# Reworked load and store loop of the sync queue in `mix_block`

A Trainium2 kernel in raw Bass, reviewed for correctness before it was run.

## The reference

~~~python
import numpy as np
import jax
import jax.numpy as jnp
def _softmax(x, axis=-1):
    return jax.nn.softmax(x, axis=axis)
def _gelu(x):
    return jax.nn.gelu(x, approximate=True)
def _silu(x):
    return jax.nn.silu(x)
def _sigmoid(x):
    return jax.nn.sigmoid(x)
def _layernorm(x, axis=-1, eps=1e-05):
    m = jnp.mean(x, axis=axis, keepdims=True)
    v = jnp.var(x, axis=axis, keepdims=True)
    return (x - m) / jnp.sqrt(v + eps)
def _scatter_add(tgt, idx, src, axis=0):
    return tgt.at[idx].add(src)
def _segment_sum(src, seg, n):
    return jax.ops.segment_sum(src, seg, n)
kernel_name = 'mk_prb_d2_jaxref_r4_dcc29a'
def setup_inputs(seed: int=0):
    np.random.seed(seed)
    _w = jnp.asarray
    def _L0_attn_setup():
        import jax, jax.numpy as jnp
        import numpy as np
        NUM_HEADS = 16
        def _rope_tables(seq_len, head_dim, dtype):
            pos = jnp.arange(seq_len, dtype=jnp.float32)
            inv = jnp.power(10000.0, -2.0 * jnp.arange(head_dim // 2, dtype=jnp.float32) / head_dim)
            ang = pos[:, None] * inv[None, :]
            cos = jnp.repeat(jnp.cos(ang), 2, axis=-1).astype(dtype)
            sin = jnp.repeat(jnp.sin(ang), 2, axis=-1).astype(dtype)
            return (cos[None, None], sin[None, None])
        def _rotate_half_interleaved(x):
            x2 = jnp.stack([-x[..., 1::2], x[..., ::2]], axis=-1)
            return x2.reshape(x.shape)
        key = jax.random.key(seed)
        k0, k1, k2, k3 = jax.random.split(key, 4)
        B, N, C = (2, 512, 256)
        s = 1.0 / np.sqrt(C)
        return {'x': jax.random.normal(k0, (B, N, C), dtype=jnp.float32), 'Wq': jax.random.normal(k1, (C, C), dtype=jnp.float32) * s, 'Wk': jax.random.normal(k2, (C, C), dtype=jnp.float32) * s, 'Wv': jax.random.normal(k3, (C, C), dtype=jnp.float32) * s}
    _L0_attn_in = _L0_attn_setup()
    def _L0_ffn_setup():
        import jax, jax.numpy as jnp
        import numpy as np
        CAPACITY_FACTOR = 1.25
        key = jax.random.key(seed)
        k1, k2, k3, k4 = jax.random.split(key, 4)
        B, S, D, E, H = (2, 512, 256, 16, 1024)
        inputs = jax.random.normal(k1, (B, S, D), dtype=jnp.float32)
        gate_w = jax.random.normal(k2, (E, D), dtype=jnp.float32) / np.float32(np.sqrt(D))
        w1 = jax.random.normal(k3, (E, D, H), dtype=jnp.float32) / np.float32(np.sqrt(D))
        w2 = jax.random.normal(k4, (E, H, D), dtype=jnp.float32) / np.float32(np.sqrt(H))
        return {'inputs': inputs, 'gate_w': gate_w, 'w1': w1, 'w2': w2}
    _L0_ffn_in = _L0_ffn_setup()
    def _L1_attn_setup():
        import jax, jax.numpy as jnp
        import numpy as np
        D_MODEL = 256
        D_STATE = 16
        D_CONV = 4
        EXPAND = 2
        D_INNER = EXPAND * D_MODEL
        DT_RANK = D_MODEL // 16
        BATCH, SEQLEN = (2, 256)
        def _mamba_fwd(hidden_states, in_proj_w, conv1d_w, conv1d_b, x_proj_w, dt_proj_w, dt_proj_b, A_log, D_param, out_proj_w):
            Bsz, L, _ = hidden_states.shape
            xz = jnp.einsum('bld,ed->ble', hidden_states, in_proj_w)
            x, z = jnp.split(xz, 2, axis=-1)
            xc = jnp.transpose(x, (0, 2, 1))
            kern = conv1d_w[:, None, :]
            conv = jax.lax.conv_general_dilated(xc, kern, window_strides=(1,), padding=[(D_CONV - 1, 0)], dimension_numbers=('NCH', 'OIH', 'NCH'), feature_group_count=D_INNER)
            u = jax.nn.silu(conv + conv1d_b[None, :, None])
            ut = jnp.transpose(u, (0, 2, 1))
            x_dbl = jnp.einsum('bld,rd->blr', ut, x_proj_w)
            dt_low = x_dbl[..., :DT_RANK]
            B_var = x_dbl[..., DT_RANK:DT_RANK + D_STATE]
            C_var = x_dbl[..., DT_RANK + D_STATE:]
            delta = jax.nn.softplus(jnp.einsum('blr,dr->bld', dt_low, dt_proj_w) + dt_proj_b)
            A = -jnp.exp(A_log)
            dA = jnp.exp(delta[..., None] * A)
            dBu = delta[..., None] * B_var[:, :, None, :] * ut[..., None]
            def step(h, inp):
                da, dbu, c = inp
                h = da * h + dbu
                y = jnp.einsum('bdn,bn->bd', h, c)
                return (h, y)
            h0 = jnp.zeros((Bsz, D_INNER, D_STATE), dtype=hidden_states.dtype)
            _, ys = jax.lax.scan(step, h0, (jnp.moveaxis(dA, 1, 0), jnp.moveaxis(dBu, 1, 0), jnp.moveaxis(C_var, 1, 0)))
            y = jnp.moveaxis(ys, 0, 1)
            y = y + ut * D_param
            out_z = y * jax.nn.silu(z)
            return jnp.einsum('bld,ed->ble', out_z, out_proj_w)
        key = jax.random.key(seed)
        ks = jax.random.split(key, 9)
        f32 = jnp.float32
        hidden_states = jax.random.normal(ks[0], (BATCH, SEQLEN, D_MODEL), dtype=f32)
        in_proj_w = jax.random.normal(ks[1], (2 * D_INNER, D_MODEL), dtype=f32) * D_MODEL ** (-0.5)
        conv1d_w = jax.random.normal(ks[2], (D_INNER, D_CONV), dtype=f32) * D_CONV ** (-0.5)
        conv1d_b = jax.random.normal(ks[3], (D_INNER,), dtype=f32) * 0.1
        x_proj_w = jax.random.normal(ks[4], (DT_RANK + 2 * D_STATE, D_INNER), dtype=f32) * D_INNER ** (-0.5)
        dt_std = DT_RANK ** (-0.5)
        dt_proj_w = jax.random.uniform(ks[5], (D_INNER, DT_RANK), dtype=f32, minval=-dt_std, maxval=dt_std)
        dt_proj_b = jax.random.normal(ks[6], (D_INNER,), dtype=f32) * 0.1
        A_log = jnp.log(jnp.tile(jnp.arange(1, D_STATE + 1, dtype=f32), (D_INNER, 1)))
        D_param = jnp.ones((D_INNER,), dtype=f32)
        out_proj_w = jax.random.normal(ks[7], (D_MODEL, D_INNER), dtype=f32) * D_INNER ** (-0.5)
        return dict(hidden_states=hidden_states, in_proj_w=in_proj_w, conv1d_w=conv1d_w, conv1d_b=conv1d_b, x_proj_w=x_proj_w, dt_proj_w=dt_proj_w, dt_proj_b=dt_proj_b, A_log=A_log, D_param=D_param, out_proj_w=out_proj_w)
    _L1_attn_in = _L1_attn_setup()
    def _L1_ffn_setup():
        import jax, jax.numpy as jnp
        import numpy as np
        BLOCK_SIZE = 32
        FP6_E2M3_MAX = 7.5
        def _build_fp6_e2m3_grid():
            vals = set()
            for bits in range(64):
                s = bits >> 5 & 1
                e = bits >> 3 & 3
                m = bits & 7
                v = m / 8.0 if e == 0 else (1.0 + m / 8.0) * 2.0 ** (e - 1)
                vals.add(-v if s else v)
            return np.array(sorted(vals), dtype=np.float32)
        _GRID = jnp.asarray(_build_fp6_e2m3_grid())
        def _nearest_on_grid(x, grid):
            idx = jnp.clip(jnp.searchsorted(grid, x), 0, grid.shape[0] - 1)
            idx_lo = jnp.maximum(idx - 1, 0)
            v_hi = grid[idx]
            v_lo = grid[idx_lo]
            return jnp.where(jnp.abs(x - v_lo) <= jnp.abs(x - v_hi), v_lo, v_hi)
        def _mx_quantize(t, eps=1e-30):
            rows, K = t.shape
            blocks = t.reshape(rows, K // BLOCK_SIZE, BLOCK_SIZE)
            scales = jnp.maximum(jnp.max(jnp.abs(blocks), axis=-1) / FP6_E2M3_MAX, eps)
            q = _nearest_on_grid(blocks / scales[..., None], _GRID)
            return (q, scales)
        key = jax.random.key(seed)
        k1, k2, k3 = jax.random.split(key, 3)
        x = jax.random.normal(k1, (8, 2048, 256), dtype=jnp.float32)
        weight = jax.random.normal(k2, (256, 256), dtype=jnp.float32) * 0.02
        bias = jax.random.normal(k3, (256,), dtype=jnp.float32) * 0.02
        return {'x': x, 'weight': weight, 'bias': bias}
    _L1_ffn_in = _L1_ffn_setup()
    _d = {'L0_attn_x': _L0_attn_in['x'], 'L0_attn_Wq': _L0_attn_in['Wq'], 'L0_attn_Wk': _L0_attn_in['Wk'], 'L0_attn_Wv': _L0_attn_in['Wv'], 'L0_ffn_gate_w': _L0_ffn_in['gate_w'], 'L0_ffn_w1': _L0_ffn_in['w1'], 'L0_ffn_w2': _L0_ffn_in['w2'], 'L1_attn_in_proj_w': _L1_attn_in['in_proj_w'], 'L1_attn_conv1d_w': _L1_attn_in['conv1d_w'], 'L1_attn_conv1d_b': _L1_attn_in['conv1d_b'], 'L1_attn_x_proj_w': _L1_attn_in['x_proj_w'], 'L1_attn_dt_proj_w': _L1_attn_in['dt_proj_w'], 'L1_attn_dt_proj_b': _L1_attn_in['dt_proj_b'], 'L1_attn_A_log': _L1_attn_in['A_log'], 'L1_attn_D_param': _L1_attn_in['D_param'], 'L1_attn_out_proj_w': _L1_attn_in['out_proj_w'], 'L1_ffn_weight': _L1_ffn_in['weight'], 'L1_ffn_bias': _L1_ffn_in['bias']}
    _x0 = _d['L0_attn_x']
    _d['L0_attn_x'] = jax.random.normal(jax.random.fold_in(jax.random.key(seed), 1), (8, 512, 256), dtype=_x0.dtype)
    del _x0
    return _d
def reference(L0_attn_x, L0_attn_Wq, L0_attn_Wk, L0_attn_Wv, L0_ffn_gate_w, L0_ffn_w1, L0_ffn_w2, L1_attn_in_proj_w, L1_attn_conv1d_w, L1_attn_conv1d_b, L1_attn_x_proj_w, L1_attn_dt_proj_w, L1_attn_dt_proj_b, L1_attn_A_log, L1_attn_D_param, L1_attn_out_proj_w, L1_ffn_weight, L1_ffn_bias):
    def _L0_attn_ref(x, Wq, Wk, Wv):
        import jax, jax.numpy as jnp
        import numpy as np
        NUM_HEADS = 16
        def _rope_tables(seq_len, head_dim, dtype):
            pos = jnp.arange(seq_len, dtype=jnp.float32)
            inv = jnp.power(10000.0, -2.0 * jnp.arange(head_dim // 2, dtype=jnp.float32) / head_dim)
            ang = pos[:, None] * inv[None, :]
            cos = jnp.repeat(jnp.cos(ang), 2, axis=-1).astype(dtype)
            sin = jnp.repeat(jnp.sin(ang), 2, axis=-1).astype(dtype)
            return (cos[None, None], sin[None, None])
        def _rotate_half_interleaved(x):
            x2 = jnp.stack([-x[..., 1::2], x[..., ::2]], axis=-1)
            return x2.reshape(x.shape)
        B, N, C = x.shape
        H = NUM_HEADS
        D = C // H
        scale = D ** (-0.5)
        def heads(y):
            return y.reshape(B, N, H, D).transpose(0, 2, 1, 3)
        q = heads(x @ Wq.T)
        k = heads(x @ Wk.T)
        v = heads(x @ Wv.T)
        cos, sin = _rope_tables(N, D, x.dtype)
        q = q * cos + _rotate_half_interleaved(q) * sin
        k = k * cos + _rotate_half_interleaved(k) * sin
        attn = jnp.einsum('bhnd,bhmd->bhnm', q, k) * scale
        attn = jax.nn.softmax(attn, axis=-1)
        out = jnp.einsum('bhnm,bhmd->bhnd', attn, v)
        return out.transpose(0, 2, 1, 3).reshape(B, N, C)
    def _L0_ffn_ref(inputs, gate_w, w1, w2):
        import jax, jax.numpy as jnp
        import numpy as np
        CAPACITY_FACTOR = 1.25
        orig_shape = inputs.shape
        D = orig_shape[-1]
        tokens = inputs.reshape(-1, D)
        T = tokens.shape[0]
        E = gate_w.shape[0]
        C = int(CAPACITY_FACTOR * T / E)
        logits = tokens @ gate_w.T
        probs = jax.nn.softmax(logits, axis=-1)
        expert_idx = jnp.argmax(probs, axis=-1)
        mask = jax.nn.one_hot(expert_idx, E, dtype=jnp.int32)
        locations = jnp.cumsum(mask, axis=0) - 1
        mask = mask * (locations < C)
        loc_oh = jax.nn.one_hot(locations, C, dtype=probs.dtype)
        sec_mask = mask[:, :, None].astype(probs.dtype) * loc_oh
        combine_weights = probs[:, :, None] * sec_mask
        dispatch = jnp.einsum('tec,td->ecd', sec_mask, tokens)
        h = jax.nn.relu(jnp.einsum('ecd,edh->ech', dispatch, w1))
        expert_out = jnp.einsum('ech,ehd->ecd', h, w2)
        ans = jnp.einsum('tec,ecd->td', combine_weights, expert_out)
        return ans.reshape(orig_shape)
    def _L1_attn_ref(hidden_states, in_proj_w, conv1d_w, conv1d_b, x_proj_w, dt_proj_w, dt_proj_b, A_log, D_param, out_proj_w):
        import jax, jax.numpy as jnp
        import numpy as np
        D_MODEL = 256
        D_STATE = 16
        D_CONV = 4
        EXPAND = 2
        D_INNER = EXPAND * D_MODEL
        DT_RANK = D_MODEL // 16
        BATCH, SEQLEN = (2, 256)
        def _mamba_fwd(hidden_states, in_proj_w, conv1d_w, conv1d_b, x_proj_w, dt_proj_w, dt_proj_b, A_log, D_param, out_proj_w):
            Bsz, L, _ = hidden_states.shape
            xz = jnp.einsum('bld,ed->ble', hidden_states, in_proj_w)
            x, z = jnp.split(xz, 2, axis=-1)
            xc = jnp.transpose(x, (0, 2, 1))
            kern = conv1d_w[:, None, :]
            conv = jax.lax.conv_general_dilated(xc, kern, window_strides=(1,), padding=[(D_CONV - 1, 0)], dimension_numbers=('NCH', 'OIH', 'NCH'), feature_group_count=D_INNER)
            u = jax.nn.silu(conv + conv1d_b[None, :, None])
            ut = jnp.transpose(u, (0, 2, 1))
            x_dbl = jnp.einsum('bld,rd->blr', ut, x_proj_w)
            dt_low = x_dbl[..., :DT_RANK]
            B_var = x_dbl[..., DT_RANK:DT_RANK + D_STATE]
            C_var = x_dbl[..., DT_RANK + D_STATE:]
            delta = jax.nn.softplus(jnp.einsum('blr,dr->bld', dt_low, dt_proj_w) + dt_proj_b)
            A = -jnp.exp(A_log)
            dA = jnp.exp(delta[..., None] * A)
            dBu = delta[..., None] * B_var[:, :, None, :] * ut[..., None]
            def step(h, inp):
                da, dbu, c = inp
                h = da * h + dbu
                y = jnp.einsum('bdn,bn->bd', h, c)
                return (h, y)
            h0 = jnp.zeros((Bsz, D_INNER, D_STATE), dtype=hidden_states.dtype)
            _, ys = jax.lax.scan(step, h0, (jnp.moveaxis(dA, 1, 0), jnp.moveaxis(dBu, 1, 0), jnp.moveaxis(C_var, 1, 0)))
            y = jnp.moveaxis(ys, 0, 1)
            y = y + ut * D_param
            out_z = y * jax.nn.silu(z)
            return jnp.einsum('bld,ed->ble', out_z, out_proj_w)
        return _mamba_fwd(hidden_states, in_proj_w, conv1d_w, conv1d_b, x_proj_w, dt_proj_w, dt_proj_b, A_log, D_param, out_proj_w)
    def _L1_ffn_ref(x, weight, bias):
        import jax, jax.numpy as jnp
        import numpy as np
        BLOCK_SIZE = 32
        FP6_E2M3_MAX = 7.5
        def _build_fp6_e2m3_grid():
            vals = set()
            for bits in range(64):
                s = bits >> 5 & 1
                e = bits >> 3 & 3
                m = bits & 7
                v = m / 8.0 if e == 0 else (1.0 + m / 8.0) * 2.0 ** (e - 1)
                vals.add(-v if s else v)
            return np.array(sorted(vals), dtype=np.float32)
        _GRID = jnp.asarray(_build_fp6_e2m3_grid())
        def _nearest_on_grid(x, grid):
            idx = jnp.clip(jnp.searchsorted(grid, x), 0, grid.shape[0] - 1)
            idx_lo = jnp.maximum(idx - 1, 0)
            v_hi = grid[idx]
            v_lo = grid[idx_lo]
            return jnp.where(jnp.abs(x - v_lo) <= jnp.abs(x - v_hi), v_lo, v_hi)
        def _mx_quantize(t, eps=1e-30):
            rows, K = t.shape
            blocks = t.reshape(rows, K // BLOCK_SIZE, BLOCK_SIZE)
            scales = jnp.maximum(jnp.max(jnp.abs(blocks), axis=-1) / FP6_E2M3_MAX, eps)
            q = _nearest_on_grid(blocks / scales[..., None], _GRID)
            return (q, scales)
        batch_shape = x.shape[:-1]
        in_features = x.shape[-1]
        x2 = x.astype(jnp.float32).reshape(-1, in_features)
        w2 = weight.astype(jnp.float32)
        xq, xs = _mx_quantize(x2)
        wq, ws = _mx_quantize(w2)
        xd = (xq * xs[..., None]).reshape(x2.shape)
        wd = (wq * ws[..., None]).reshape(w2.shape)
        out = xd @ wd.T + bias
        return out.reshape(*batch_shape, -1)
    x = L0_attn_x
    xn = _layernorm(x, axis=-1)
    x = x + _L0_attn_ref(xn, L0_attn_Wq, L0_attn_Wk, L0_attn_Wv) + _L0_ffn_ref(xn, L0_ffn_gate_w, L0_ffn_w1, L0_ffn_w2)
    xn = _layernorm(x, axis=-1)
    x = x + _L1_attn_ref(xn, L1_attn_in_proj_w, L1_attn_conv1d_w, L1_attn_conv1d_b, L1_attn_x_proj_w, L1_attn_dt_proj_w, L1_attn_dt_proj_b, L1_attn_A_log, L1_attn_D_param, L1_attn_out_proj_w) + _L1_ffn_ref(xn, L1_ffn_weight, L1_ffn_bias)
    return x
_drawn_inputs = setup_inputs
def setup_inputs(seed=0):
    import zlib
    import numpy as np
    out = dict(_drawn_inputs(seed))
    spreads = {'L1_attn_D_param': (1.0, 0.2)}
    factors = {'L1_ffn_bias': 3.714}
    for name, (base, spread) in spreads.items():
        noise = np.random.default_rng([zlib.crc32(name.encode()), seed]).standard_normal(out[name].shape)
        drawn = base * np.exp(spread * noise) if base else spread * noise
        out[name] = jnp.asarray(drawn.astype(out[name].dtype))
    for name, factor in factors.items():
        out[name] = (out[name] * factor).astype(out[name].dtype)
    return out
~~~

## The kernel before

This version passed the check below.

Parts that the change does not touch are left out, as marked.

~~~python
from contextlib import ExitStack
import concourse.bass as bass
from concourse import mybir
F32 = mybir.dt.float32
BF16 = mybir.dt.bfloat16
I32 = mybir.dt.int32
U32 = mybir.dt.uint32
ALU = mybir.AluOpType
ACT = mybir.ActivationFunctionType
AX = mybir.AxisListType
P = 128
BATCH, SEQ, DM = 8, 512, 256
TT = SEQ // P
NT = BATCH * TT
KD = DM // P
HEADS, HD = 16, 16
GH = 4
GROUPS = HEADS // GH
VW = 32
EXPERTS, HID = 16, 1024
HC = HID // P
CAP = int(1.25 * BATCH * SEQ / EXPERTS)
SLOTS = EXPERTS * CAP
SLOT_TILES = [(0, P), (P, P), (2 * P, CAP - 2 * P)]
DI = 512
DC = DI // P
NS = 16
DTR = 16
TAPS = 4
NG = 4
EPS = 1e-5
SCALE = HD ** -0.5
QB = 32
NBLK = DM // QB
GRID_MAX = 7.5
K_PARTS = [0, 1, 2, 0, 1, 0]
Q_PARTS = [0, 0, 0, 1, 1, 2]
STACK = HD * len(K_PARTS)
MROWS = 3
def route_block(nc, io, sb):
    with ExitStack() as ctx:
        def buf(name, shape, dt=F32):
            return ctx.enter_context(nc.sbuf_tensor(name, shape, dt))
        def sem(name):
            return ctx.enter_context(nc.semaphore(name))
# ... lines 46 to 68 left out
        xt_ps = ctx.enter_context(nc.psum_tensor("xt_ps1", [P, KD, SEQ], F32))
        lg_ps = ctx.enter_context(nc.psum_tensor("lg_ps", [P, TT, EXPERTS], F32))
        cum_ps = ctx.enter_context(nc.psum_tensor("cum_ps", [P, NT, EXPERTS], F32))
        tot_ps = ctx.enter_context(nc.psum_tensor("tot_ps", [P, NT, EXPERTS], F32))
# ... lines 73 to 90 left out
        pow_set = sem("pow_set")
        with nc.Block() as block:
            @block.sync
            def _(sp):
                for b in range(BATCH):
                    sp.dma_start(x_in[:, b * TT:(b + 1) * TT, :],
                                 io["x"][b].rearrange("(t p) c -> p t c", p=P)).then_inc(x_loaded, 16)
# ... lines 98 to 109 left out
            def _(dve):
                nc.vector.memset(ones[:, :], 1.0)
                nc.vector.memset(zero_nt[:, :], 0.0)
                nc.vector.memset(power[:, :], -0.5).then_inc(pow_set, 1)
                dve.wait_ge(x_loaded, 16 * BATCH)
                with dve.Fori(0, BATCH) as b:
                    dve.drain()
                    for t in range(TT):
# ... lines 118 to 125 left out
                dve.wait_ge(rstd_ready, 1)
                with dve.Fori(0, BATCH) as b:
                    dve.wait_ge(xt_copied, b * 2 + 1)
                    dve.wait_ge(xn_kept, b + 1)
# ... lines 130 to 133 left out
                    n.then_inc(xn_ready, 1)
                dve.wait_ge(logits_copied, BATCH)
                nc.vector.tensor_reduce(top[:, :], logits[:, :, :], AX.X, ALU.max)
                dve.drain()
# ... lines 138 to 179 left out
            def _(pool):
# ... lines 181 to 184 left out
                pool.wait_ge(slots_ready, 1)
                pool.wait_ge(xn_kept, BATCH + 1)
                pool.wait_ge(zero_filled, 16 * (SLOTS // (zeros.shape[1] // DM * P) + 1))
                for t in range(NT):
# ... lines 189 to 193 left out
            def _(act):
                act.sem_inc(xt_copied, 1)
                act.sem_inc(xn_kept, 1)
                with act.Fori(0, BATCH) as b:
                    act.wait_ge(xn_ready, b + 1)
                    nc.scalar.activation(sb["xn"][:, bass.ds(b * TT, TT), :], xn_cur[:, :, :], ACT.Copy).then_inc(xn_kept, 1)
# ... lines 200 to 207 left out
            def _(pe):
                pe.wait_ge(const_loaded, 64)
                with pe.Fori(0, BATCH) as b:
                    pe.wait_ge(xn_ready, b + 1)
                    for k in range(KD):
# ... lines 213 to 228 left out
def attend_block(nc, io, sb):
    with ExitStack() as ctx:
        def buf(name, shape, dt=F32):
            return ctx.enter_context(nc.sbuf_tensor(name, shape, dt))
        def sem(name):
            return ctx.enter_context(nc.semaphore(name))
# ... lines 235 to 261 left out
        ps = ctx.enter_context(nc.psum_tensor("ps2", [P, 8, SEQ], F32))
# ... lines 263 to 298 left out
        ST = [0, 2]
        S0 = 4
        PV = 6
        TURN = 7
        QK = [(0, 1), (2, 3), (6, 7), (4, 5)]
        V0 = 0
        ROWS = [2, 0]
        HIDE = [6, 2]
        E_OUT = [(4, 5), (6, 3)]
        STEPS = 2 * TT
        ALL = GROUPS * STEPS
        LOOK = 14
        PB = 4
        TILES = len(SLOT_TILES)
        with nc.Block() as block:
            @block.sync
            def _(sp):
# ... lines 316 to 319 left out
                sp.sem_inc(e_stored, 16)
                with sp.Fori(0, BATCH) as b:
                    sp.wait_ge(x1_ready, b + 1)
                    sp.wait_ge(x1_stored, b * 16 + 16)
# ... lines 324 to 347 left out
                    sp.wait_ge(x1_ready, b + 2)
                    sp.dma_start(io["x1"][b], att[:, :, :]).then_inc(x1_stored, 16)
                    for i in range(2):
                        for j, (s0, n) in enumerate(SLOT_TILES):
                            sp.wait_ge(e_copied, (2 * b + i) * TILES + j + 1)
                            sp.dma_start(io["expert_out"][bass.ds((2 * b + i) * CAP + s0, n), :], e_out[0:n, i, j, :]).then_inc(e_stored, 16)
                sp.wait_ge(x1_stored, BATCH * 16 + 16)
                sp.wait_ge(e_stored, EXPERTS * TILES * 16 + 16)
            @block.gpsimd
            def _(pool):
# ... lines 358 to 364 left out
                pool.sem_inc(x1_ready, 1)
                with pool.Fori(0, BATCH) as b:
                    pool.wait_ge(x_loaded, b * 16 + 16)
                    pool.wait_ge(o_scaled, b * GROUPS + GROUPS + 1)
                    nc.gpsimd.tensor_tensor(att[:, :, :], att[:, :, :], x_res[:, :, :], ALU.add).then_inc(x1_ready, 1)
            @block.scalar
            def _(act):
                with act.Fori(0, BATCH) as b:
                    nc.scalar.activation(xn_cur[:, :, :], sb["xn"][:, bass.ds(b * TT, TT), :], ACT.Copy).then_inc(xn_copied, 1)
                    for k in range(KD):
# ... lines 375 to 400 left out
            def _(dve):
                dve.sem_inc(o_scaled, 1)
                dve.wait_ge(const_loaded, 48)
                with dve.Fori(0, BATCH) as b:
                    for side in range(2):
                        for i in range(2):
# ... lines 407 to 473 left out
            def _(pe):
                pe.wait_ge(const_loaded, 48)
                pe.sem_inc(e_done, 1)
                pe.wait_ge(set_up, 1)
                with pe.Fori(0, BATCH) as b:
                    pe.wait_ge(xn_copied, b + 1)
                    for k in range(KD):
# ... lines 481 to 569 left out
                        for t in range(TT):
                            x = nc.tensor.transpose(ps[:, TURN, t * P:(t + 1) * P], o_sb[:, t * P:(t + 1) * P], sb["ident"][:, :])
                        x.then_inc(o_turned, 1)
                    pe.wait_ge(rope_done, b * 4 + 2)
                    turn_rows(0)
                    pe.wait_ge(rope_done, b * 4 + 3)
                    for h in range(HC):
                        hide(0, h)
                    pe.wait_ge(rope_done, b * 4 + 4)
                    for j in range(TILES):
                        expert_out(0, j)
                    pe.wait_ge(stacked, (b + 1) * 16 * 2 * len(K_PARTS))
                    pe.wait_ge(v_copied, b * 2 + 2)
                    pe.wait_ge(e_copied, (2 * b + 1) * TILES)
                    for n in range(LOOK):
                        scores(n, 0)
                        scores(n, 1)
                        if n == 0:
                            turn_rows(1)
                        elif n <= HC:
                            hide(1, n - 1)
                        elif n <= HC + TILES:
                            expert_out(1, n - HC - 1)
                        if n == STEPS + 1:
                            turn_maxima(0)
                    pe.wait_ge(e_copied, (2 * b + 2) * TILES)
                    for n in range(ALL):
                        scores_t(n)
                        if n + LOOK < ALL:
                            scores(n + LOOK, 0)
                        if n:
                            weigh(n - 1)
                        g, s = n // STEPS, n % STEPS
                        if g and s == 1:
                            turn_values(g - 1)
                        if n + LOOK < ALL:
                            scores(n + LOOK, 1)
                        ahead = n + LOOK - 1
                        if ahead % STEPS == 0 and ahead // STEPS in range(2, GROUPS + 1):
                            turn_maxima(ahead // STEPS - 1)
                    weigh(ALL - 1)
                    turn_values(GROUPS - 1)
def mix_block(nc, io, sb):
    with ExitStack() as ctx:
        def buf(name, shape, dt=F32):
            return ctx.enter_context(nc.sbuf_tensor(name, shape, dt))
        def sem(name):
            return ctx.enter_context(nc.semaphore(name))
        in_w = buf("in_w", [P, KD, 2 * DI])
        conv_w = buf("conv_w", [P, DC, TAPS])
        conv_b = buf("conv_b", [P, DC, 1])
        x_w = buf("x_w", [P, DC, 2 * NS + DTR])
        dt_w = buf("dt_w", [DTR, DI])
        dt_b = buf("dt_b", [P, DC, 1])
        a_neg = buf("a_neg", [P, DC, NS])
        d_par = buf("d_par", [P, DC, 1])
        d_diag = buf("d_diag", [P, DC, P])
        out_w = buf("out_w", [P, DC, DM])
        fw_t = buf("fw_t", [P, KD, DM])
        bias = buf("bias", [P, DM])
        pick = buf("pick", [3 * 2 * NS, 2 * NS, P], BF16)
        neg_half = buf("neg_half", [P, TT])
        slot_cur = buf("slot_cur", [P, TT], I32)
        gate_cur = buf("gate_cur", [P, TT])
        e_rows = buf("e_rows", [P, TT, DM])
        x2 = buf("x2", [P, TT, DM])
        res = buf("res", [P, 2, TT, DM])
        stats = buf("stats3", [P, TT, 6])
        moments = buf("moments3", [P, TT, 2])
        rstd = buf("rstd3", [P, TT])
        xn = buf("xn3", [P, TT, DM])
        xn_t = buf("xn_t3", [P, 2, KD, SEQ])
        x_pad = buf("x_pad", [P, DC, TAPS - 1 + SEQ])
        u = buf("u", [P, DC, SEQ])
        sz = buf("sz", [P, DC, SEQ])
        bc_mid = buf("bc_mid", [2 * NS, SEQ], BF16)
        bc_parts = buf("bc_parts", [3 * 2 * NS, 2, SEQ], BF16)
        dt_low = buf("dt_low", [DTR, SEQ])
        delta = buf("delta", [P, 2, DC, SEQ])
        du = buf("du", [P, 2, DC, SEQ])
        bc = buf("bc", [P, 2, 2, NG, SEQ])
        decay = buf("decay", [P, 2, NG, SEQ])
        work = buf("work3", [P, 4, NG, SEQ])
        absmax = buf("absmax", [P, TT * NBLK])
        inv_scale = buf("inv_scale", [P, TT * NBLK])
        quant_t = buf("quant_t", [P, 2, KD, SEQ])
        ps = ctx.enter_context(nc.psum_tensor("ps3", [P, 8, SEQ], F32))
        SPREAD, TURN = 4, 6
        bc_rest = e_rows[0:2 * NS, 0:SEQ // DM, :].rearrange("p t d -> p (t d)")
        const_loaded = sem("const_loaded3")
        a_ready = sem("a_ready")
        diag_ready = sem("diag_ready")
        set_up = sem("set_up3")
        w_quant = sem("w_quant")
        w_turned = sem("w_turned")
        w_copied = sem("w_copied")
        slot_ready = sem("slot_ready")
        e_gathered = sem("e_gathered")
        x1_loaded = sem("x1_loaded")
        x2_ready = sem("x2_ready")
        var_ready = sem("var_ready")
        rstd_ready = sem("rstd_ready3")
        xn_ready = sem("xn_ready3")
        res_ready = sem("res_ready")
        xt_done = sem("xt_done3")
        xt_copied = sem("xt_copied3")
        in_done = sem("in_done")
        in_taken = sem("in_taken")
        conv_done = sem("conv_done")
        u_ready = sem("u_ready")
        xp_done = sem("xp_done")
        bc_split = sem("bc_split")
        dt_copied = sem("dt_copied")
        dt_done = sem("dt_done")
        dt_taken = sem("dt_taken")
        log_ready = sem("log_ready")
        delta_ready = sem("delta_ready")
        z_done = sem("z_done")
        z_taken = sem("z_taken")
        sz_ready = sem("sz_ready")
        bc_done = sem("bc_done")
        bc_ready = sem("bc_ready")
        decay_ready = sem("decay_ready")
        drive_ready = sem("drive_ready")
        state_ready = sem("state_ready")
        read_ready = sem("read_ready")
        summed = sem("summed")
        y_ready = sem("y_ready")
        quant_ready = sem("quant_ready")
        quant_turned = sem("quant_turned")
        quant_copied = sem("quant_copied")
        out_done = sem("out_done")
        out_ready = sem("out_ready")
        out_stored = sem("out_stored")
        CONSTS = 11
        PIECES = NS // NG * DC
        UNITS = PIECES
        HALVES = 2
        def run(eng, step):
            step(0, lambda K, k: k, True, False)
            with eng.Fori(0, (BATCH - 2) // 2) as i:
                step(1, lambda K, k: i * (2 * K) + (K + k), False, False)
                step(0, lambda K, k: i * (2 * K) + (2 * K + k), False, False)
            step(1, lambda K, k: (BATCH - 1) * K + k, False, True)
        def after(at):
            return lambda K, k: at(K, K + k)
        def before(at):
            return lambda K, k: at(K, k - K)
        FIRST = lambda K, k: k
        FINAL = lambda K, k: (BATCH - 1) * K + k
        def quantise(dve, k, tiles):
            cols = tiles * DM
            t = xn[:, 0:tiles, :]
            blk = t.rearrange("p t (n c) -> p (t n) c", c=QB)
            n = tiles * NBLK
            halves = t.rearrange("p (h t) c -> p h (t c)", h=2)
            scr = x_pad[:, 0:2, TAPS - 1:TAPS - 1 + cols // 2]
            amax, rec = absmax[:, 0:n], inv_scale[:, 0:n]
            wide = [P, n, QB]
            if k:
                dve.drain()
            if k == 0:
                nc.vector.tensor_reduce(amax, blk, AX.X, ALU.max, apply_absolute_value=True)
            elif k == 1:
                nc.vector.tensor_scalar(amax, amax, 1.0 / GRID_MAX, 1e-30, ALU.mult, ALU.max)
            elif k == 2:
                nc.vector.reciprocal(rec, amax)
            elif k == 3:
                nc.vector.tensor_tensor(blk, blk, rec.unsqueeze(2).broadcast_to(wide), ALU.mult)
            elif k == 4:
                nc.vector.tensor_scalar(scr.bitcast(I32), halves.bitcast(I32), 0x7F800000, None, ALU.bitwise_and)
            elif k == 5:
                nc.vector.tensor_scalar(scr, scr, 1.0, 4.0, ALU.max, ALU.min)
            elif k == 6:
                nc.vector.scalar_tensor_tensor(halves, scr, -2.0 ** -22, halves, ALU.mult, ALU.add)
            elif k == 7:
                nc.vector.scalar_tensor_tensor(halves, scr, 1.5 * 2.0 ** 20, halves, ALU.mult, ALU.add)
            elif k == 8:
                nc.vector.scalar_tensor_tensor(halves, scr, -1.5 * 2.0 ** 20, halves, ALU.mult, ALU.add)
            else:
                return nc.vector.tensor_tensor(blk, blk, amax.unsqueeze(2).broadcast_to(wide), ALU.mult)
        QUANT_STEPS = 10
        with nc.Block() as block:
            @block.sync
            def _(sp):
                for dst, src in ((in_w[:, :, :], io["in_proj_t"].rearrange("(k p) c -> p k c", p=P)),
                                 (conv_w[:, :, :], io["conv_w"]), (conv_b[:, :, :], io["conv_b"]),
                                 (x_w[:, :, :], io["x_proj_t"]), (dt_w[:, :], io["dt_proj_t"]), (dt_b[:, :, :], io["dt_b"]),
                                 (a_neg[:, :, :], io["a_log"]), (d_par[:, :, :], io["d_param"]), (out_w[:, :, :], io["out_proj_t"]),
                                 (xn[:, 0:2, :], io["fw"].rearrange("(t p) c -> p t c", p=P)),
                                 (bias[:, :], io["fbias"].broadcast_to([P, DM]))):
                    sp.dma_start(dst, src).then_inc(const_loaded, 16)
                sp.dma_start(x2[:, :, :], io["x1"][0]).then_inc(x1_loaded, 16)
                def load(b, src):
                    sp.wait_ge(xn_ready, b(1, 1))
                    sp.wait_ge(res_ready, b(1, 1))
                    sp.dma_start(x2[:, :, :], src).then_inc(x1_loaded, 16)
                def store(b, par, dst):
                    sp.wait_ge(out_ready, b(HALVES, HALVES))
                    sp.dma_start(dst.rearrange("(t p) c -> p t c", p=P), res[:, par, :, :]).then_inc(out_stored, 16)
                load(FIRST, io["x1"][1])
                later = io["x1"][2:].rearrange("(i j) p t d -> i j p t d", j=2)
                outs = io["out"].rearrange("(i j) s d -> i j s d", j=2)
                with sp.Fori(0, (BATCH - 2) // 2) as i:
                    for j in range(2):
                        load(lambda K, k: i * (2 * K) + ((1 + j) * K + k), later[i, j])
                        store(lambda K, k: i * (2 * K) + (j * K + k), j, outs[i, j])
                store(before(FINAL), 0, io["out"][BATCH - 2])
                store(FINAL, 1, io["out"][BATCH - 1])
                sp.wait_ge(out_stored, BATCH * 16)
            @block.gpsimd
            def _(pool):
                nc.gpsimd.memset(pick[:, :, :], 0.0)
                pool.drain()
                nc.gpsimd.memset(neg_half[:, :], -0.5)
                pool.drain()
                nc.gpsimd.memset(x_pad[:, :, 0:TAPS - 1], 0.0)
                pool.drain()
                nc.gpsimd.memset(decay[:, :, :, 0:1], 0.0)
                pool.drain()
                for part in range(3):
                    pool.drain()
                    s = nc.gpsimd.affine_select(out=pick[:, :, :], in_=pick[:, :, :], compare_op=ALU.not_equal, fill=1.0,
                                                base=-part * 2 * NS, pattern=[[-1, 2 * NS], [0, P]], channel_multiplier=1)
                s.then_inc(set_up, 1)
                def gather(f, first):
                    if not first:
                        pool.wait_ge(x2_ready, f(1, 0))
                    nc.gpsimd.tensor_copy(slot_cur[:, :], sb["slot"][:, bass.ds(f(TT, 0), TT)])
                    nc.gpsimd.tensor_copy(gate_cur[:, :], sb["gate"][:, bass.ds(f(TT, 0), TT)]).then_inc(slot_ready, 1)
                    pool.drain()
                    for t in range(TT):
                        nc.gpsimd.indirect_dma_start(e_rows[:, t, :], None, io["expert_out"],
                                                     bass.IndirectOffsetOnAxis(slot_cur[:, t:t + 1].bitcast(U32), 0)).then_inc(e_gathered, 16)
                def root(f):
                    pool.wait_ge(var_ready, f(1, 1))
                    nc.gpsimd.tensor_tensor(rstd[:, :], rstd[:, :], neg_half[:, :], ALU.pow).then_inc(rstd_ready, 1)
                def add_bias(f, par, stored):
                    if stored:
                        pool.wait_ge(out_stored, f(16, -16))
                    pool.wait_ge(x2_ready, f(1, 1))
                    nc.gpsimd.tensor_tensor(res[:, par, :, :], x2[:, :, :], bias[:, :].unsqueeze(1).broadcast_to([P, TT, DM]),
                                            ALU.add).then_inc(res_ready, 1)
                def scale_input(f, par):
                    pool.wait_ge(delta_ready, f(1, 1))
                    nc.gpsimd.tensor_tensor(du[:, par, :, :], delta[:, par, :, :], u[:, :, :], ALU.mult)
                    pool.drain()
                def step(par, at, first, last):
                    f = after(at)
                    for n in range(PIECES):
                        g, c = n // DC, n % DC
                        if c == 0:
                            pool.wait_ge(bc_ready, at(UNITS, 4 * g + 2))
                        if n >= 4 or not first:
                            pool.wait_ge(summed, at(PIECES, n - 3))
                        nc.gpsimd.tensor_tensor(work[:, n % 4, :, :], bc[:, g % 2, 0, :, :],
                                                du[:, par, c, :].unsqueeze(1).broadcast_to([P, NG, SEQ]), ALU.mult).then_inc(drive_ready, 1)
                        if last:
                            continue
                        if n == 0:
                            gather(f, False)
                        elif n == 5:
                            root(f)
                        elif n == 12:
                            add_bias(f, 1 - par, not first)
                        elif n == 15:
                            scale_input(f, 1 - par)
                gather(FIRST, True)
                pool.wait_ge(const_loaded, (CONSTS) * 16)
                root(FIRST)
                add_bias(FIRST, 0, False)
                scale_input(FIRST, 0)
                run(pool, step)
            @block.scalar
            def _(act):
                act.wait_ge(const_loaded, CONSTS * 16)
                nc.scalar.activation(a_neg[:, :, :], a_neg[:, :, :], ACT.Exp)
                act.drain()
                nc.scalar.activation(a_neg[:, :, :], a_neg[:, :, :], ACT.Copy, scale=-1.0).then_inc(a_ready, 1)
                for c in range(DC):
                    e = nc.scalar.activation(d_diag[:, c, :], sb["ident"][:, :], ACT.Copy, scale=d_par[:, c, :])
                e.then_inc(diag_ready, 1)
                for k in range(KD):
                    act.wait_ge(w_turned, k + 1)
                    nc.scalar.activation(fw_t[:, k, :], ps[:, TURN + k, 0:DM], ACT.Copy).then_inc(w_copied, 1)
                act.wait_ge(set_up, 1)
                act.drain()
                def copy_turned(f, par):
                    for k in range(KD):
                        act.wait_ge(xt_done, f(KD, k + 1))
                        nc.scalar.activation(xn_t[:, par, k, :], ps[:, TURN + k, :], ACT.Copy).then_inc(xt_copied, 1)
                def take_x(f, c):
                    act.wait_ge(in_done, f(DC, c + 1))
                    bank = ps[:, TURN + c % 2, :]
                    nc.scalar.activation(x_pad[:, c, TAPS - 1:], bank, ACT.Copy)
                    nc.scalar.activation(u[:, c, :], bank, ACT.Identity, scale=conv_w[:, c, TAPS - 1:TAPS],
                                         bias=conv_b[:, c, :]).then_inc(in_taken, 1)
                def silu_u(f):
                    act.wait_ge(conv_done, f(DC, DC))
                    nc.scalar.activation(u[:, :, :], u[:, :, :], ACT.Silu).then_inc(u_ready, 1)
                def copy_dt(f):
                    act.wait_ge(xp_done, f(1, 1))
                    nc.scalar.activation(dt_low[:, :], ps[2 * NS:2 * NS + DTR, TURN, :], ACT.Copy).then_inc(dt_copied, 1)
                def take_dt(f, par, c):
                    act.wait_ge(dt_done, f(DC, c + 1))
                    nc.scalar.activation(delta[:, par, c, :], ps[:, TURN + 1 - c % 2, :], ACT.Identity, bias=dt_b[:, c, :]).then_inc(dt_taken, 1)
                def log_part(par):
                    act.drain()
                    nc.scalar.activation(du[:, par, :, :], delta[:, par, :, :], ACT.Abs)
                    act.drain()
                    nc.scalar.activation(du[:, par, :, :], du[:, par, :, :], ACT.Exp, scale=-1.0)
                    act.drain()
                    nc.scalar.activation(du[:, par, :, :], du[:, par, :, :], ACT.Ln, bias=1.0).then_inc(log_ready, 1)
                def copy_unit(at, n, first):
                    g, i = n // 4, n % 4
                    act.wait_ge(bc_done, at(UNITS, n + 1))
                    if g >= 2 or not first:
                        act.wait_ge(read_ready if i >= 2 else drive_ready, at(PIECES, 4 * (g - 1)))
                    nc.scalar.activation(bc[:, g % 2, i // 2, 2 * (i % 2):2 * (i % 2) + 2, :], ps[:, SPREAD:SPREAD + 2, :],
                                         ACT.Copy).then_inc(bc_ready, 1)
                def copy_quant(at, par):
                    for k in range(KD):
                        act.wait_ge(quant_turned, at(KD, k + 1))
                        nc.scalar.activation(quant_t[:, par, k, :], ps[:, TURN + k, :], ACT.Copy).then_inc(quant_copied, 1)
                def take_z(at, c):
                    act.wait_ge(z_done, at(DC, c + 1))
                    nc.scalar.activation(sz[:, c, :], ps[:, TURN + 1 - c % 2, :], ACT.Copy).then_inc(z_taken, 1)
                def step(par, at, first, last):
                    f = after(at)
                    for n in range(PIECES):
                        g, c = n // DC, n % DC
                        if n == 0:
                            act.wait_ge(delta_ready, at(1, 1))
                        if n >= 2 or not first:
                            act.wait_ge(state_ready, at(PIECES, n - 1))
                        for j in range(NG):
                            e = nc.scalar.activation(decay[:, n % 2, j, 1:], delta[:, par, c, 1:], ACT.Exp,
                                                     scale=a_neg[:, c, g * NG + j:g * NG + j + 1])
                        e.then_inc(decay_ready, 1)
                        if n + 3 < UNITS:
                            copy_unit(at, n + 3, first)
                        elif not last:
                            copy_unit(f, n + 3 - UNITS, False)
                        if n == 3:
                            copy_quant(at, par)
                        if n == 13:
                            if not first:
                                act.wait_ge(out_done, at(HALVES, 0))
                            for k in range(2):
                                take_z(at, k)
                        elif n == 14:
                            for k in range(2, DC):
                                take_z(at, k)
                            act.drain()
                            nc.scalar.activation(sz[:, :, :], sz[:, :, :], ACT.Silu).then_inc(sz_ready, 1)
                        if last:
                            continue
                        if n == 5:
                            copy_turned(f, 1 - par)
                        elif n in (6, 7):
                            if n == 6:
                                act.wait_ge(quant_turned, at(KD, KD))
                            take_x(f, 2 * n - 12)
                            take_x(f, 2 * n - 11)
                        elif n == 10:
                            silu_u(f)
                        elif n == 11:
                            copy_dt(f)
                        elif n == 12:
                            for k in range(DC):
                                take_dt(f, 1 - par, k)
                            log_part(1 - par)
                copy_turned(FIRST, 0)
                for c in range(DC):
                    take_x(FIRST, c)
                silu_u(FIRST)
                copy_dt(FIRST)
                for c in range(DC):
                    take_dt(FIRST, 0, c)
                log_part(0)
                for n in range(3):
                    copy_unit(FIRST, n, True)
                run(act, step)
            @block.vector
            def _(dve):
                def add_experts(f):
                    dve.wait_ge(slot_ready, f(1, 1))
                    dve.wait_ge(x1_loaded, f(16, 16))
                    dve.wait_ge(e_gathered, f(TT * 16, TT * 16))
                    for t in range(TT):
                        r = nc.vector.scalar_tensor_tensor(x2[:, t, :], e_rows[:, t, :], gate_cur[:, t:t + 1], x2[:, t, :],
                                                           ALU.mult, ALU.add)
                    r.then_inc(x2_ready, 1)
                    dve.drain()
                    for t in range(TT):
                        nc.vector.bn_stats(stats[:, t, :], x2[:, t, :])
                def variance():
                    dve.drain()
                    for t in range(TT):
                        nc.vector.bn_aggr(moments[:, t, :], stats[:, t, :])
                    dve.drain()
                    nc.vector.tensor_scalar(rstd[:, :], moments[:, :, 1], EPS, None, ALU.add).then_inc(var_ready, 1)
                def normalise(f):
                    dve.wait_ge(rstd_ready, f(1, 1))
                    for t in range(TT):
                        r = nc.vector.tensor_scalar(xn[:, t, :], x2[:, t, :], moments[:, t, 0:1], rstd[:, t:t + 1],
                                                    ALU.subtract, ALU.mult)
                    r.then_inc(xn_ready, 1)
                def convolve(f, c):
# ... lines 979 to 1015 left out
                def step(par, at, first, last):
                    f, p = after(at), before(at)
                    for n in range(PIECES):
                        dve.wait_ge(decay_ready, at(PIECES, n + 1))
# ... lines 1020 to 1076 left out
                run(dve, step)
                read(FINAL, PIECES - 1)
                for c in range(1, DC):
                    gate_y(FINAL, c)
                for h in range(HALVES):
                    finish(FINAL, 1, h)
            @block.tensor
            def _(pe):
# ... lines 1085 to 1141 left out
                def step(par, at, first, last):
                    f, p = after(at), before(at)
                    for n in range(PIECES):
                        if n + 4 < UNITS:
# ... lines 1146 to 1212 left out
                run(pe, step)
                sum_states(FINAL, PIECES - 1)
                pe.wait_ge(z_taken, BATCH * DC)
                pe.wait_ge(y_ready, BATCH * DC)
                for t in range(TT):
                    out_proj(1, t)
_INS = ["x", "attn_w", "cos", "sin", "gate_t", "w1", "w2", "in_proj_t", "conv_w", "conv_b", "x_proj_t", "dt_proj_t",
        "dt_b", "a_log", "d_param", "out_proj_t", "fw", "fbias", "ident", "tri", "rev"]
def layer_kernel(nc, io):
    io["dispatch"] = nc.dram_tensor("dispatch", (SLOTS, DM), F32, kind="Internal").ap()
    io["expert_out"] = nc.dram_tensor("expert_out", (SLOTS + P, DM), F32, kind="Internal").ap()
    io["parts"] = nc.dram_tensor("qk_parts", (3, 4, P, SEQ), BF16, kind="Internal").ap()
    io["maxima"] = nc.dram_tensor("maxima", (MROWS * GH, SEQ), BF16, kind="Internal").ap()
    io["x1"] = nc.dram_tensor("x1", (BATCH, P, TT, DM), F32, kind="Internal").ap()
    with ExitStack() as ctx:
        sb = {
            "ident": ctx.enter_context(nc.sbuf_tensor("ident_sb", [P, P], F32)),
            "slot": ctx.enter_context(nc.sbuf_tensor("slot_sb", [P, NT], I32)),
            "gate": ctx.enter_context(nc.sbuf_tensor("gate_sb", [P, NT], F32)),
        }
        with nc.sbuf_tensor("xn_sb", [P, NT, DM], F32) as xn:
# ... lines 1234 to 1237 left out
def layout(inputs):
    import numpy as np
    i = {k: np.asarray(v) for k, v in inputs.items()}
    swap = np.arange(DM) ^ 1
# ... lines 1242 to 1245 left out
    cos = np.tile(np.repeat(np.cos(ang), 2, axis=-1).T, (P // HD, 1))
    sin = np.tile(np.repeat(np.sin(ang), 2, axis=-1).T, (P // HD, 1))
    sin = sin * np.where(np.arange(P) % 2 == 0, -1.0, 1.0)[:, None]
    chan = lambda a: np.ascontiguousarray(a.reshape(DC, P, -1).transpose(1, 0, 2))
    order = np.concatenate([np.arange(DTR, DTR + 2 * NS), np.arange(DTR)])
    return {
# ... lines 1252 to 1260 left out
        "rev": np.tile(EXPERTS - np.arange(EXPERTS, dtype=np.float32), (P, 1)),
    }
def kernel(**inputs):
    import numpy as np
    import concourse.bacc as bacc
    from concourse.bass_utils import run_bass_kernel_spmd
    nc = bacc.Bacc("TRN2", target_bir_lowering=False, num_devices=1)
    arrays = {f"in_{k}": np.ascontiguousarray(v) for k, v in layout(inputs).items()}
    io = {k: nc.dram_tensor(f"in_{k}", arrays[f"in_{k}"].shape, mybir.dt.from_np(arrays[f"in_{k}"].dtype),
                            kind="ExternalInput").ap() for k in _INS}
    io["out"] = nc.dram_tensor("out_0", (BATCH, SEQ, DM), F32, kind="ExternalOutput").ap()
# ... lines 1272 to 1275 left out
~~~

## The change

The sync engine's schedule in `mix_block` is rotated so that each loop trip stores finished batches and then fetches the x1 rows needed three batches later. The loads of x1[1] and x1[2] are peeled in front of the loop. The loop runs two trips of two batches, and a static tail handles the remaining stores and the last load. A helper `at(b)` gives the semaphore targets for a fixed batch.

~~~diff
--- before.py
+++ after.py
@@ -766,17 +766,22 @@
                     sp.dma_start(x2[:, :, :], src).then_inc(x1_loaded, 16)
                 def store(b, par, dst):
                     sp.wait_ge(out_ready, b(HALVES, HALVES))
                     sp.dma_start(dst.rearrange("(t p) c -> p t c", p=P), res[:, par, :, :]).then_inc(out_stored, 16)
+                at = lambda b: lambda K, k: b * K + k
                 load(FIRST, io["x1"][1])
-                later = io["x1"][2:].rearrange("(i j) p t d -> i j p t d", j=2)
+                load(at(1), io["x1"][2])
+                pairs = (BATCH - 3) // 2
+                later = io["x1"][3:3 + 2 * pairs].rearrange("(i j) p t d -> i j p t d", j=2)
                 outs = io["out"].rearrange("(i j) s d -> i j s d", j=2)
-                with sp.Fori(0, (BATCH - 2) // 2) as i:
+                with sp.Fori(0, pairs) as i:
                     for j in range(2):
-                        load(lambda K, k: i * (2 * K) + ((1 + j) * K + k), later[i, j])
                         store(lambda K, k: i * (2 * K) + (j * K + k), j, outs[i, j])
-                store(before(FINAL), 0, io["out"][BATCH - 2])
-                store(FINAL, 1, io["out"][BATCH - 1])
+                        load(lambda K, k: i * (2 * K) + ((2 + j) * K + k), later[i, j])
+                for b in range(2 * pairs, BATCH):
+                    store(at(b), b % 2, io["out"][b])
+                    if b + 3 < BATCH:
+                        load(at(b + 2), io["x1"][b + 3])
                 sp.wait_ge(out_stored, BATCH * 16)
             @block.gpsimd
             def _(pool):
                 nc.gpsimd.memset(pick[:, :, :], 0.0)
~~~

## The check

The check is the build for the chip, then a run in the instruction-level simulator with its race detector on. The run must end, and the outputs must be finite and agree with the reference within bounds. The ways it can end:

A. it passes
B. a data race: two accesses to the same memory (SBUF, PSUM or DRAM) that nothing orders, a PSUM bank conflict among them
C. a semaphore race: a wait that different increments can meet, or an increment or clear that is not ordered with a wait and can change what the wait sees
D. deadlock or hang: instructions wait on each other for ever, whether the build finds the cycle, the simulator stops, or the run times out
E. NaN or inf turns up in an output or on the way
F. wrong values: finite, but they differ from the reference by more than the check allows
G. a read of memory that was never written or still holds another tile's data, or an access out of bounds
H. the build refuses the kernel: no space, an operand or instruction that the hardware rules do not allow, or a check of the builder such as low-precision accumulation
I. the chip stops the program with an error

## The review, before the run

Only the SP program of `mix_block` changes, so the main question is which DMAs it issues, in which order and behind which waits.

**Order of the queue, trip by trip (BATCH = 8).**
- Before: load 1, then for each of three trips load 2+2i+j followed by store 2i+j, then stores 6 and 7. That unrolls to L1 L2 S0 L3 S1 L4 S2 L5 S3 L6 S4 L7 S5 S6 S7.
- After: `pairs = (BATCH - 3) // 2` is 2. L1 and L2 are peeled. The loop gives S0 L3 S1 L4, then S2 L5 S3 L6. The tail `range(2 * pairs, BATCH)` covers b = 4..7 and gives S4 L7 S5 S6 S7, because `b + 3 < BATCH` holds only for b = 4.
- The two sequences are the same. Blocking on SP therefore cannot form a cycle that was absent before.

**Load waits.** `load` evaluates `b(1, 1)`.
- `at(1)` gives 2 for x1[2].
- In the loop `i * (2 * K) + ((2 + j) * K + k)` is 2i+j+3, while `later[i, j]` is x1[3+2i+j].
- `at(b + 2)` with b = 4 gives 7 for x1[7].

So x1[m] always waits for `xn_ready` and `res_ready` to reach m, as before.

**`x2`.** One buffer is written by the load, updated in place by `add_experts`, and read by `bn_stats`, `normalise` and the Pool's `add_bias`. The two waits cover the last DVE reader and the Pool reader of batch m-1. Only one load is ever in flight: `xn_ready` reaching m needs batch m-1 normalised, which needs its own `x1_loaded` wait. Hence `x1_loaded` cannot be met by a mixture of two transfers. The Trainium skill's page "DMA: Bandwidth & Descriptors" warns of that hazard when two DMAs share a semaphore. There are still eight loads, worth 128.

**Store waits.** `store` evaluates `b(HALVES, HALVES)`.
- In the loop this is 4i+2j+2 for batch 2i+j.
- In the tail it is 2b+2, so 10, 12, 14 and 16.

These are the old targets.

**`res` parity.** In the loop `par` is j. In the tail `b % 2` gives 0, 1, 0, 1 for batches 4 to 7. This matches the parity that `step` alternates and the old final pair (6 with 0, 7 with 1).

**`out_stored`.** Eight stores add 128, matching `sp.wait_ge(out_stored, BATCH * 16)`. The Pool's `pool.wait_ge(out_stored, f(16, -16))` before it refills a half of `res` asks for a·16 during step a. Stores 0..a-1 supply that, and store a cannot be issued before a later step produces its `out_ready`. This is unchanged.

**Indices and shapes.** `io["x1"][3:3 + 2 * pairs]` is [3:7], four batches. It splits evenly with `j=2` into [2, 2, P, TT, DM], and i takes 0 and 1. `outs` is [4, 2, SEQ, DM], indexed with the same i. The static `io["out"][b]` and `io["x1"][b + 3]` have the same forms that were already used. Batches 0..3 are stored in the loop and 4..7 in the tail, each once. x1[0] still comes from the load beside the constants.

**Python scoping.** `at` takes `b` as an argument of its own, so the tail loop cannot rebind it late. The lambdas in the loop are called at once inside `load` and `store`. The local name `at` does not reach the other engines' `step` arguments. `FIRST` and `FINAL` remain defined for their other users.

**Build.** Register-valued waits and DMA addresses have the same form as before. The loop has two trips instead of three, and a few more static instructions follow it.

**Numerics and initialisation.** No computed value or buffer changes.

The place that deserves the least trust is the boundary between loop and tail: the slice end 7, the start 2·pairs = 4 and the lone load for b = 4. The numbers close there: L6 is the last load in the loop and L7 the only one in the tail.

Chances: A 96%, B 1%, C 0.5%, D 1%, E 0.2%, F 0.5%, G 0.3%, H 0.4%, I 0.1%.

Forecast: A

## The result

The version passed the check.

## An earlier try

An earlier version of this change deadlocked:

~~~text
DeadlockException: Deadlock detected!
simulate(): machine quiescent with 26 timeline(s) still parked — deadlock:
  core 0 I-2579: parked on SemWait { wait: SyncWait { sync_type: semaphore, id: 167, ant_name: Some("var_ready"), wait_mode: sem_ge_reg, wait_value: None, wait_reg: Some("Pool_tmp_2576") }, receive_overhead_ns: 35 }
  core 0 I-2581: parked on DeviceAcquire { device: Engine { engine: Pool, component: WAIT_STAGE }, role: OTHER, parts: DeviceParts { mask: 65535, mode: 0 } }
  core 0 I-3080: parked on SemWait { wait: SyncWait { sync_type: semaphore, id: 191, ant_name: Some("state_ready"), wait_mode: sem_ge_reg, wait_value: None, wait_reg: Some("Activation_tmp_3014") }, receive_overhead_ns: 8 }
  core 0 I-3081: parked on DeviceAcquire { device: Engine { engine: Activation, component: WAIT_STAGE }, role: OTHER, parts: DeviceParts { mask: 65535, mode: 0 } }
  core 0 I-3082: parked on DeviceAcquire { device: Engine { engine: Activation, component: WAIT_STAGE }, role: OTHER, parts: DeviceParts { mask: 65535, mode: 0 } }
  core 0 I-3083: parked on DeviceAcquire { device: Engine { engine: Activation, component: WAIT_STAGE }, role: OTHER, parts: DeviceParts { mask: 65535, mode: 0 } }
[cut]
~~~

From that version to this one:

~~~diff
--- before.py
+++ after.py
@@ -761,27 +761,32 @@
                     sp.dma_start(dst, src).then_inc(const_loaded, 16)
                 sp.dma_start(x2[:, :, :], io["x1"][0]).then_inc(x1_loaded, 16)
                 def load(b, src):
                     sp.wait_ge(xn_ready, b(1, 1))
                     sp.wait_ge(res_ready, b(1, 1))
                     sp.dma_start(x2[:, :, :], src).then_inc(x1_loaded, 16)
                 def store(b, par, dst):
                     sp.wait_ge(out_ready, b(HALVES, HALVES))
                     sp.dma_start(dst.rearrange("(t p) c -> p t c", p=P), res[:, par, :, :]).then_inc(out_stored, 16)
+                at = lambda b: lambda K, k: b * K + k
                 load(FIRST, io["x1"][1])
-                later = io["x1"][2:].rearrange("(i j) p t d -> i j p t d", j=2)
+                load(at(1), io["x1"][2])
+                pairs = (BATCH - 3) // 2
+                later = io["x1"][3:3 + 2 * pairs].rearrange("(i j) p t d -> i j p t d", j=2)
                 outs = io["out"].rearrange("(i j) s d -> i j s d", j=2)
-                with sp.Fori(0, (BATCH - 2) // 2) as i:
+                with sp.Fori(0, pairs) as i:
                     for j in range(2):
                         store(lambda K, k: i * (2 * K) + (j * K + k), j, outs[i, j])
-                        load(lambda K, k: i * (2 * K) + ((1 + j) * K + k), later[i, j])
-                store(before(FINAL), 0, io["out"][BATCH - 2])
-                store(FINAL, 1, io["out"][BATCH - 1])
+                        load(lambda K, k: i * (2 * K) + ((2 + j) * K + k), later[i, j])
+                for b in range(2 * pairs, BATCH):
+                    store(at(b), b % 2, io["out"][b])
+                    if b + 3 < BATCH:
+                        load(at(b + 2), io["x1"][b + 3])
                 sp.wait_ge(out_stored, BATCH * 16)
             @block.gpsimd
             def _(pool):
                 nc.gpsimd.memset(pick[:, :, :], 0.0)
                 pool.drain()
                 nc.gpsimd.memset(neg_half[:, :], -0.5)
                 pool.drain()
                 nc.gpsimd.memset(x_pad[:, :, 0:TAPS - 1], 0.0)
                 pool.drain()
~~~

## Why

**The SP order decides.** SP issues in program order and stops at a wait, so the position of each load among the stores matters. Write Lm for the load of `io["x1"][m]` and Sb for the store of `io["out"][b]`.

- Kernel before the change: L1 L2 S0 L3 S1 L4 S2 L5 S3 L6 S4 L7 S5 S6 S7.
- Earlier try: L1 S0 L2 S1 L3 S2 L4 and so on.
- This version: L1 and L2 peeled, two trips giving S0 L3 S1 L4 and S2 L5 S3 L6, then the tail S4 L7 S5 S6 S7.

The first and third lists are identical. The second put S0 ahead of L2, and that run ended in `DeadlockException`.

**What the earlier try shows.** S0 waits for `out_ready` to reach 2. The last batch's `finish(FINAL, 1, h)` stands after `run(dve, step)`, so a batch is finished one step late, and batch 0 is finished in the step of batch 1. That same step prepares batch 2: `add_experts` waits for `x1_loaded` at `f(16, 16)`, which is 48 and needs L2.

In the earlier try SP therefore held L2 behind a wait on `out_ready`. If the Vector engine meets the `x1_loaded` wait before the finish of batch 0, each waits for the other. The Pool's parked wait on `var_ready` in `root` and the Activation wait on `state_ready` fit a stopped Vector engine. The line `load(at(1), io["x1"][2])` in front of the loop, with `(2 + j) * K + k` inside it, breaks that cycle. L2 now needs only `xn_ready` and `res_ready` at 2, which come from preparing batch 1.

**`x2` reuse.** Lm waits for `xn_ready` and `res_ready` at m, so the last Vector reader (`normalise`) and the Pool's `add_bias` of batch m-1 are done. In the loop the target is 2i+j+3 for `later[i, j]`, which is x1[3+2i+j]; in the tail it is `at(b + 2)`, 7 for x1[7].

Neighbouring slips, not run:
- `at(b + 1)` would wait for 6, as L6 does, and L7, issued right after S4, could write `x2` before the Pool's `add_bias` of batch 6 had read it, since that first waits for S4 to complete.
- `at(b + 3)` would wait for 8, which needs batch 7 normalised and hence L7 itself: a hang.
- Leaving the slice at `io["x1"][2:]` would load x1[2] to x1[5] in the loop where x1[3] to x1[6] are due, giving wrong values.

**Stores and `res`.** Targets are 4i+2j+2 in the loop and 2b+2 in the tail (10, 12, 14, 16). Parity `b % 2` continues j. Before refilling a half, the Pool waits for `out_stored` at `f(16, -16)`, which is 16a in the step of batch a and covers S0 to S(a-1). Each of the eight stores is issued once, so the final wait on 128 is met.

**Not settled.** The tool text is cut before any SP or Vector wait. The body of the Vector engine's `step` is left out, so where `add_experts` and `finish` stand in it is inferred. The trip on which the earlier try stopped is not printed.

## On a chip

A chip run, not shown here, would still have to show that the loads and stores land under real DMA timing. The Trainium skill's page "DMA: Bandwidth & Descriptors" says only the full count of 16 means that a DMA's data has landed; by the code, the printed wait on `x1_loaded` in `mix_block` asks for full multiples of 16 and a new `x2` load is issued only after the previous one has been consumed.

## The review in hindsight

The forecast was right. The deciding step was to unroll both versions into one list of loads and stores and find "The two sequences are the same." With the wait targets, the rows loaded and stored and the halves of `res` also unchanged, no new cycle, race or count could arise, and the remaining work was arithmetic at the seam: slice end 7, tail start 4, one load at b = 4.

The review did not work out why the order matters. It noted that a store needs a later step, but did not go on to say that S0 ahead of L2 would block SP. The earlier try's deadlock shows how small that margin is. This does not weaken the verdict, because equality with a passing order is the stronger argument.

## What to carry to other kernels

When a loop of blocking DMAs on one queue is rotated or peeled, write out the whole issue order before and after, with the wait target beside each item. Where the list, the targets, the transfers and the other engines' programs are all the same, the order gives no new wait cycle, whereas the earlier try, which moved each store of the loop ahead of a load, deadlocked. Where a software pipeline finishes a batch one step late, check that every load needed by that later step is issued before the store that waits on it. Then check the seam: the slice bounds, the parity and the first and last target of the static tail.
